# A change to a kernel

A Trainium2 kernel in Tile for eight cores. Each change is traced through the code before it is run; then its result is given, and at the end why.

## The inputs

From the reference program:

~~~python
kernel_name = 'mk_sandwich_d1_jaxref_r4_f4a655'
~~~

The reference program's inputs, by name, type and shape, before any split over the cores:

~~~text
L0_attn_x: bfloat16 [4, 1024, 256]
L0_attn_norm_w: bfloat16 [256]
L0_attn_in_proj_w: bfloat16 [256, 1024]
L0_attn_conv_w: bfloat16 [512, 1, 4]
L0_attn_dt_w: bfloat16 [512, 512]
L0_attn_dt_b: bfloat16 [512]
L0_attn_A_log: bfloat16 [512, 16]
L0_attn_B_w: bfloat16 [512, 16]
L0_attn_C_w: bfloat16 [512, 16]
L0_attn_D_skip: bfloat16 [512]
L0_attn_out_proj_w: bfloat16 [512, 256]
L0_ffn_gate_w: bfloat16 [256, 8]
L0_ffn_Wg: bfloat16 [8, 256, 704]
L0_ffn_Wu: bfloat16 [8, 256, 704]
L0_ffn_Wd: bfloat16 [8, 704, 256]
L0_ffn_Sg: bfloat16 [256, 352]
L0_ffn_Su: bfloat16 [256, 352]
L0_ffn_Sd: bfloat16 [352, 256]
~~~

## The kernel

This version passes the check below.

~~~python
import contextlib
import concourse.bass as bass
import concourse.tile as tile
from concourse import mybir
from concourse.libnrt import (
    PhysicalAddress,
    TRN2_NUM_CORES_PER_NODE,
    get_dma_mask_from_physical,
    logical_to_physical_core_id,
)
from concourse.kernels.custom_comms.operand import DstId, remote_transfer
from concourse.masks import make_identity, make_upper_triangular
F32, F16, BF = mybir.dt.float32, mybir.dt.float16, mybir.dt.bfloat16
ACT = mybir.ActivationFunctionType
OP = mybir.AluOpType
GROUPS = [list(range(8))]
ET = mybir.EngineType
T, D, DI, NS, NE, IM, ISH = 1024, 256, 512, 16, 8, 704, 352
TM = 256
NCH = 4
HC = 128
CAP = 192
NOSLOT = 1000.0
def input_shard_spec():
    return {
        "L0_attn_x": (("core_a", "core_b"), None, None),
        "L0_attn_dt_w": (None, "hbm"),
        "L0_attn_dt_b": ("hbm",),
        "L0_attn_A_log": ("hbm", None),
        "L0_attn_D_skip": ("hbm",),
    }
def core_at(arm, rank):
    base = arm.logical - arm.logical % 8
    return logical_to_physical_core_id((base + rank) % TRN2_NUM_CORES_PER_NODE, arm.node_id_4, trn_type="TRN2")
def kernel(tc, ins, outs):
    nc = tc.nc
    V, S, G, P, Y = nc.vector, nc.scalar, nc.gpsimd, nc.tensor, nc.sync
    I = {k.replace("L0_attn_", "").replace("L0_ffn_", ""): v for k, v in ins.items()}
    out = outs[0]
    pid = Y.partition_id()
    hh = Y.snap(pid % 2)
    own = Y.snap(hh * 256)
    oth = Y.snap(256 - hh * 256)
    es = contextlib.ExitStack()
    with es:
        es.enter_context(tc.manual_schedule(engines={ET.Activation, ET.DVE, ET.PE, ET.Pool, ET.SP}))
        cst = es.enter_context(tc.sbuf_pool(name="cst", bufs=1))
        big = es.enter_context(tc.sbuf_pool(name="big", bufs=1))
        st = es.enter_context(tc.sbuf_pool(name="st", bufs=4))
        dr = es.enter_context(tc.tile_pool(name="dr", bufs=1, space=bass.MemoryType.DRAM))
        pre_stack = contextlib.ExitStack()
        pre = pre_stack.enter_context(tc.sbuf_pool(name="pre", bufs=1))
        xin = pre.tile([128, 8, D], BF, name="xin")
        xsrc = I["x"][0, :, :].rearrange("(n p) d -> p n d", p=128)
        win = pre.tile([128, 2, 1024], BF, name="win")
        wsrc = I["in_proj_w"][:, :].rearrange("(k p) m -> p k m", p=128)
        cw = pre.tile([128, 4, 4], BF, name="cw")
        csrc = I["conv_w"][:, 0, :]
        wdt = pre.tile([128, 4, 256], BF, name="wdt")
        wbc = pre.tile([128, 4, 32], BF, name="wbc")
        wo = cst.tile([128, 4, 256], BF, name="wo")
        alog = pre.tile([128, 2, 16], BF, name="alog")
        S.dma_start(out=xin[:, 0:4, :], in_=xsrc[:, 0:4, :])
        S.dma_start(out=alog[:], in_=I["A_log"][:, :].rearrange("(k p) s -> p k s", p=128))
        HALF = ((0, own), (1, oth))
        for j, o in HALF:
            Y.dma_start(out=win[:, :, 512 + j * 256:512 + (j + 1) * 256], in_=wsrc[:, :, bass.ds(o + 512, 256)])
            Y.dma_start(out=win[:, :, j * 256:(j + 1) * 256], in_=wsrc[:, :, bass.ds(o, 256)])
            Y.dma_start(out=cw[:, 2 * j:2 * j + 2, :], in_=csrc[bass.ds(o, 256), :].rearrange("(k p) c -> p k c", p=128))
        nw = pre.tile([128, 2], BF, name="nw")
        S.dma_start(out=nw[:], in_=I["norm_w"][:].rearrange("(k p) -> p k", p=128))
        S.dma_start(out=xin[:, 4:8, :], in_=xsrc[:, 4:8, :])
        for j, o in HALF:
            sl = slice(2 * j, 2 * j + 2)
            Y.dma_start(out=wbc[:, sl, 0:16], in_=I["B_w"][bass.ds(o, 256), :].rearrange("(k p) c -> p k c", p=128))
            Y.dma_start(out=wbc[:, sl, 16:32], in_=I["C_w"][bass.ds(o, 256), :].rearrange("(k p) c -> p k c", p=128))
            Y.dma_start(out=wdt[:, sl, :], in_=I["dt_w"][bass.ds(o, 256), :].rearrange("(k p) c -> p k c", p=128))
        dtb = pre.tile([1, 256], BF, name="dtb")
        Y.dma_start(out=dtb[:], in_=I["dt_b"][:].rearrange("(o f) -> o f", o=1))
        dsk = pre.tile([128, 2], BF, name="dsk")
        Y.dma_start(out=dsk[:], in_=I["D_skip"][:].rearrange("(k p) -> p k", p=128))
        ident = cst.tile([128, 128], F16, name="ident")
        make_identity(nc, ident[:])
        nhalf = cst.tile([128, 8], F32, name="nhalf")
        G.memset(nhalf[:], -0.5)
        cwf = pre.tile([128, 4, 4], F32, name="cwf")
        cdg = pre.tile([128, 4, 4, 128], F16, name="cdg")
        dskf = pre.tile([128, 2], F32, name="dskf")
        ddg = pre.tile([128, 2, 128], F16, name="ddg")
        nwf = pre.tile([128, 2], F32, name="nwf")
        Aexp = pre.tile([128, 2, 16], F16, name="Aexp")
        adg = pre.tile([128, 2, NS, 128], F16, name="adg")
        wgs = big.tile([128, NE - 1, 2, IM], BF, name="wg")
        wus = big.tile([128, NE - 1, 2, IM], BF, name="wu")
        wg = [wgs[:, e] for e in range(NE - 1)]
        wu = [wus[:, e] for e in range(NE - 1)]
        sg = big.tile([128, 2, ISH], BF, name="sg")
        su = big.tile([128, 2, ISH], BF, name="su")
        sd = big.tile([128, 3, 256], BF, name="sd")
        gw = cst.tile([128, 2, 8], BF, name="gw")
        xo = cst.tile([128, NCH, D], BF, name="xo")
        def load_weights(part):
            if part == 0:
                for j, o in HALF:
                    Y.dma_start(out=wo[:, 2 * j:2 * j + 2, :], in_=I["out_proj_w"][bass.ds(o, 256), :].rearrange("(k p) c -> p k c", p=128))
                Y.dma_start(out=gw[:], in_=I["gate_w"][:, :].rearrange("(k p) e -> p k e", p=128))
                Y.dma_start(out=xo[:], in_=I["x"][0, :, :].rearrange("(c hf p) d -> hf p c d", hf=2, p=128)[bass.ds(hh, 1), :, :, :].rearrange("o p c d -> (o p) c d"))
                Y.dma_start(out=sg[:, :, 0:ISH], in_=I["Sg"][:, :].rearrange("(k p) i -> p k i", p=128))
                Y.dma_start(out=su[:, :, 0:ISH], in_=I["Su"][:, :].rearrange("(k p) i -> p k i", p=128))
                Y.dma_start(out=sd[:, 0:2, :], in_=I["Sd"][0:256, :].rearrange("(k p) d -> p k d", p=128))
                Y.dma_start(out=sd[0:96, 2, :], in_=I["Sd"][256:352, :])
            for e in range(2 * part, min(2 * part + 2, NE - 1)):
                Y.dma_start(out=wg[e], in_=I["Wg"][e].rearrange("(k p) i -> p k i", p=128))
                Y.dma_start(out=wu[e], in_=I["Wu"][e].rearrange("(k p) i -> p k i", p=128))
        ybuf = big.tile([128, 2, NCH, 2, HC], F16, name="ybuf")
        yrecv = big.tile([128, NCH, 2, HC], F16, name="yrecv")
        yown = big.tile([128, NCH, 2, HC], F16, name="yown")
        zT = big.tile([128, 2, 512], F16, name="zT")
        x1 = big.tile([128, NCH, D], F32, name="x1")
        zt = big.tile([128, NCH, D], F16, name="zt")
        mask = big.tile([128, NCH, 8], F16, name="mask")
        comb = big.tile([128, NCH, 8], F16, name="comb")
        posm = big.tile([128, NCH, 8], F16, name="posm")
        flag = big.tile([128, 1], mybir.dt.int32, name="flag")
        iota = cst.tile([128, CAP], F16, name="iota")
        G.iota(iota[:], pattern=[[1, CAP]], base=0, channel_multiplier=0, allow_small_or_imprecise_dtypes=True)
        upper = cst.tile([128, 128], F16, name="upper")
        make_upper_triangular(nc, upper[:], diag=False)
        ones = cst.tile([128, 128], F16, name="ones")
        G.memset(ones[:], 1.0)
        fin = big.tile([128, NCH, D], BF, name="fin")
        hv = V.snap(V.partition_id() % 2)
        def rstd_of(var_ap, eps, n, tag, mul=1.0):
            r = st.tile([128, n], F32, name=tag + str(n))
            V.tensor_scalar(out=r[:], in0=var_ap, scalar1=mul, scalar2=eps, op0=OP.mult, op1=OP.add)
            G.tensor_tensor(out=r[:], in0=r[:], in1=nhalf[:, 0:n], op=OP.pow)
            return r
        def stats(srcs, tag):
            n = len(srcs)
            mv = st.tile([128, n, 2], F32, name=f"mv{tag}{n}")
            s6 = st.tile([128, n, 6], F32, name=f"s6{tag}{n}")
            for i, s in enumerate(srcs):
                V.bn_stats(out=s6[:, i, :], in_=s)
            for i in range(n):
                V.bn_aggr(out=mv[:, i, :], in_=s6[:, i, :])
            return mv
        def neg_mean_r(mv, r, n, tag):
            m = st.tile([128, n], F32, name=f"nm{tag}{n}")
            V.scalar_tensor_tensor(out=m[:], in0=mv[:, :, 0], scalar=-1.0, in1=r[:], op0=OP.mult, op1=OP.mult)
            return m
        def pair_exchange(c0, c1, name):
            dst = yrecv[:, c0:c1].rearrange("p c j t -> p (c j t)")
            with tc.collective(replica_groups=GROUPS, shared_outs=[dst], sems=1, stream=name) as tcc:
                for arm in tc.SwitchCoreId([ET.Pool], n=4 * TRN2_NUM_CORES_PER_NODE):
                    rank = arm.logical % 8
                    ph = core_at(arm, rank ^ 1)
                    pa = PhysicalAddress.from_phys(ph)
                    mask = get_dma_mask_from_physical(arm.pa.phys, ph)
                    src = ybuf[:, (rank ^ 1) % 2, c0:c1].rearrange("p c j t -> p (c j t)")
                    tcc.remote_dma_fused([remote_transfer(dst_ids=[DstId(rid=pa.rid, pnc=pa.pnc)], dma_engine_mask=mask,
                                                          remote_sem=tcc.sems[0].sem, src=src, dst=dst)])
                    tcc.wait_inc(tcc.sems[0], bin(mask).count("1"), acquire=[dst])
            w = (c1 - c0) * 256
            V.tensor_copy(out=yown[:, c0:c1].rearrange("p c j t -> p (c j t)"),
                          in_=ybuf[:].rearrange("p q c j t -> p (q c j t)")[:, bass.ds(hv * 1024 + c0 * 256, w)])
        scan_psum = contextlib.ExitStack()
        pm = scan_psum.enter_context(tc.psum_pool(name="pms", bufs=2))
        pt = scan_psum.enter_context(tc.psum_pool(name="pt", bufs=3))
        py = scan_psum.enter_context(tc.psum_pool(name="py", bufs=1))
        def gate1(cs):
            ps = []
            for i, c in enumerate(cs):
                ptile = pm.tile([128, D], F32, name="px" if i % 2 else "pg")
                for k in range(4):
                    src = yown if k < 2 else yrecv
                    P.matmul(ptile[:], lhsT=src[:, c, k % 2, :], rhs=wo[:, k, :], start=(k == 0), stop=(k == 3))
                ps.append(ptile)
            n = len(cs)
            mv = stats([p[:] for p in ps], "o")
            r = rstd_of(mv[:, :, 1], 1e-5, n, "ro")
            if n > 1:
                nm = neg_mean_r(mv, r, n, "o")
            for i, c in enumerate(cs):
                if n > 1:
                    S.activation(out=x1[:, c, :], in_=ps[i][:], func=ACT.Identity, scale=r[:, i:i + 1], bias=nm[:, i:i + 1])
                else:
                    V.tensor_scalar(out=x1[:, c, :], in0=ps[i][:], scalar1=mv[:, i, 0:1], scalar2=r[:, i:i + 1], op0=OP.subtract, op1=OP.mult)
        def gate1b(cs):
            n = len(cs)
            V.tensor_tensor(out=x1[:, cs[0]:cs[0] + n, :], in0=x1[:, cs[0]:cs[0] + n, :], in1=xo[:, cs[0]:cs[0] + n, :], op=OP.add)
            mv = stats([x1[:, c, :] for c in cs], "z")
            r = rstd_of(mv[:, :, 1], 1e-5, n, "rz")
            return mv, r
        def gate2a(cs, mv, r):
            n = len(cs)
            pl = pm.tile([128, n, 8], F32, name="px")
            if n > 1:
                nm = neg_mean_r(mv, r, n, "z")
            for i, c in enumerate(cs):
                if n > 1:
                    S.activation(out=zt[:, c, :], in_=x1[:, c, :], func=ACT.Identity, scale=r[:, i:i + 1], bias=nm[:, i:i + 1])
                else:
                    V.tensor_scalar(out=zt[:, c, :], in0=x1[:, c, :], scalar1=mv[:, i, 0:1], scalar2=r[:, i:i + 1], op0=OP.subtract, op1=OP.mult)
                pz = pt.tile([128, 2, 128], F16, name="ptr")
                for k in range(2):
                    P.transpose(pz[:, k, :], zt[:, c, k * 128:(k + 1) * 128], ident[:])
                if n > 1:
                    S.activation(out=zT[:, :, c * 128:(c + 1) * 128], in_=pz[:], func=ACT.Copy)
                else:
                    V.tensor_copy(out=zT[:, :, c * 128:(c + 1) * 128], in_=pz[:])
                for k in range(2):
                    P.matmul(pl[:, i, :], lhsT=zT[:, k, c * 128:(c + 1) * 128], rhs=gw[:, k, :], start=(k == 0), stop=(k == 1))
            return pl
        def gate2b(cs, pl):
            n = len(cs)
            c0 = cs[0]
            sl = slice(c0, c0 + n)
            m8 = st.tile([128, n, 8], F32, name=f"m8{n}")
            for i in range(n):
                V.max(out=m8[:, i, :], in_=pl[:, i, :])
            V.tensor_tensor(out=mask[:, sl, :], in0=pl[:], in1=m8[:, :, 1:2].broadcast_to([128, n, 8]), op=OP.is_ge)
            lg = st.tile([128, n, 8], F32, name=f"lg{n}")
            V.tensor_tensor(out=lg[:], in0=pl[:], in1=m8[:, :, 0:1].broadcast_to([128, n, 8]), op=OP.subtract)
            pp = pm.tile([128, n, 8], F32, name="pg")
            for i, c in enumerate(cs):
                P.matmul(pp[:, i, :], lhsT=upper[:], rhs=mask[:, c, :], start=True, stop=(c == 0))
                for q in range(c):
                    P.matmul(pp[:, i, :], lhsT=ones[:], rhs=mask[:, q, :], start=False, stop=(q == c - 1))
            S.activation(out=lg[:], in_=lg[:], func=ACT.Exp)
            m2 = st.tile([128, n, 8], F32, name=f"m2{n}")
            V.tensor_scalar(out=m2[:], in0=mask[:, sl, :], scalar1=-NOSLOT, scalar2=NOSLOT, op0=OP.mult, op1=OP.add)
            V.tensor_tensor(out=posm[:, sl, :], in0=pp[:], in1=m2[:], op=OP.add)
            V.tensor_tensor(out=lg[:], in0=lg[:], in1=mask[:, sl, :], op=OP.mult)
            den = st.tile([128, n, 1], F32, name=f"den{n}")
            V.tensor_reduce(out=den[:], in_=lg[:], axis=mybir.AxisListType.X, op=OP.add)
            V.reciprocal(out=den[:], in_=den[:])
            V.tensor_tensor(out=comb[:, sl, :], in0=lg[:], in1=den[:].broadcast_to([128, n, 8]), op=OP.mult)
        def overflow_flag():
            pn = pm.tile([128, 8], F32, name="pg")
            for q in range(NCH):
                P.matmul(pn[:], lhsT=ones[:], rhs=mask[:, q, :], start=(q == 0), stop=(q == NCH - 1))
            mx = st.tile([128, 1], F32, name="mx")
            V.tensor_reduce(out=mx[:], in_=pn[:], axis=mybir.AxisListType.X, op=OP.max)
            V.tensor_scalar(out=flag[:], in0=mx[:], scalar1=CAP + 0.5, scalar2=None, op0=OP.is_gt)
        with tc.sbuf_pool(name="ph", bufs=1) as ph, tc.sbuf_pool(name="wk1", bufs=2) as wk, tc.sbuf_pool(name="w3", bufs=3) as w3, tc.sbuf_pool(name="wb", bufs=1) as wb:
            xnT = ph.tile([128, 2, T], F16, name="xnT")
            xi = ph.tile([128, 4, 4 + T], F16, name="xi")
            V.memset(xi[:, :, 0:4], 0.0)
            xc = ph.tile([128, 4, NCH, TM], F16, name="xc")
            dts = ph.tile([128, 2, NCH, 3, HC], F16, name="dts")
            us = ph.tile([128, 2, NCH, 2, HC], F16, name="us")
            ucb = {}
            ones16 = ph.tile([16, 128], F32, name="ones16")
            V.memset(ones16[:], 1.0)
            ones1 = ph.tile([1, TM], BF, name="ones1")
            V.memset(ones1[:], 1.0)
            bcd = dr.tile([NCH, 32, TM], F16, name="bcd")
            bbs, cbs, abs_, bus, hls = {}, {}, {}, {}, {}
            def norm_tiles(lo, hi):
                mv = stats([xin[:, t, :] for t in range(lo, hi)], f"p{lo}")
                r2 = rstd_of(mv[:, :, 1], 1e-11, hi - lo, "rp", mul=1.0 + 1e-6)
                return mv, r2
            def xn_part(lo, base, mv, r2):
                ptr = pt.tile([128, 2, 256], F16, name="ptr")
                for t in range(lo, lo + 2):
                    xn = wk.tile([128, D], F16, name="xn")
                    V.tensor_scalar(out=xn[:], in0=xin[:, t, :], scalar1=mv[:, t - base, 0:1], scalar2=r2[:, t - base:t - base + 1], op0=OP.subtract, op1=OP.mult)
                    for k in range(2):
                        P.transpose(ptr[:, k, (t - lo) * 128:(t - lo + 1) * 128], xn[:, k * 128:(k + 1) * 128], ident[:])
                return lo, ptr
            def xn_copy(part, eng):
                lo, ptr = part
                for k in range(2):
                    dst = xnT[:, k, lo * 128:lo * 128 + 256]
                    if eng is S:
                        S.activation(out=dst, in_=ptr[:, k, :], func=ACT.Copy, scale=nwf[:, k:k + 1])
                    else:
                        V.tensor_scalar(out=dst, in0=ptr[:, k, :], scalar1=nwf[:, k:k + 1], scalar2=None, op0=OP.mult)
            def gate(j, t0, n, name, dst):
                pg = (pt if name == "ptr" else pm).tile([128, n], F32, name=name)
                for k in range(2):
                    P.matmul(pg[:], lhsT=win[:, k, 512 + j * 128:512 + (j + 1) * 128], rhs=xnT[:, k, t0:t0 + n], start=(k == 0), stop=(k == 1))
                S.activation(out=dst, in_=pg[:], func=ACT.Silu)
            def inner(j, t0, n, name, src):
                px = pm.tile([128, n], F32, name=name)
                for k in range(2):
                    P.matmul(px[:], lhsT=win[:, k, j * 128:(j + 1) * 128], rhs=xnT[:, k, t0:t0 + n], start=(k == 0), stop=(k == 1))
                V.tensor_tensor(out=xi[:, j, 4 + t0:4 + t0 + n], in0=src, in1=px[:], op=OP.mult)
            def conv(c, j, name):
                t0 = c * TM
                pc = pm.tile([128, TM], F32, name=name)
                for k in range(4):
                    P.matmul(pc[:], lhsT=cdg[:, j, k, :], rhs=xi[:, j, t0 + 1 + k:t0 + 1 + k + TM], start=(k == 0), stop=(k == 3))
                S.activation(out=xc[:, j, c, :].rearrange("p (r k) -> p r k", r=2), in_=pc[:].rearrange("p (k r) -> p r k", r=2), func=ACT.Copy)
            prs, pcs = {}, {}
            def bcproj(c, names):
                pb = pm.tile([32, TM], F32, name=names[0])
                for k in range(4):
                    P.matmul(pb[:], lhsT=wbc[:, k, :], rhs=xc[:, k, c, :], start=(k == 0), stop=(k == 3))
                bc = wk.tile([32, TM], F16, name="bc")
                S.activation(out=bc[:], in_=pb[:], func=ACT.Copy)
                Y.dma_start(out=bcd[c], in_=bc[:])
                pc = pm.tile([16, HC], F32, name=names[1])
                for k in range(4):
                    P.matmul(pc[:], lhsT=wbc[:, k, 16:32], rhs=xc[:, k, c, 0:HC], start=(k == 0), stop=(k == 3))
                ce = wk.tile([16, HC], F32, name="ce")
                S.activation(out=ce[:], in_=pc[:], func=ACT.Copy)
                prs[c] = wk.tile([16, HC], F32, name="pr")
                (V if c == 0 else G).tensor_tensor(out=prs[c][:], in0=bc[0:16, 0:HC], in1=ce[:], op=OP.mult)
            def bcast(c):
                bbs[c] = wb.tile([128, NS, TM], F16, name="bb")
                cbs[c] = wk.tile([128, NS, TM], F16, name="cb")
                step = 8 if c == 0 else 16
                for s0 in range(0, 16, step):
                    Y.dma_start(out=bbs[c][:, s0:s0 + step, :], in_=bcd[c, s0:s0 + step, :].partition_broadcast(128))
                Y.dma_start(out=cbs[c][:], in_=bcd[c, 16:32, :].partition_broadcast(128))
            pds = {}
            def dt_mm(c, j, name):
                pd = pm.tile([128, TM], F32, name=name)
                for k in range(4):
                    P.matmul(pd[:], lhsT=wdt[:, k, j * 128:(j + 1) * 128], rhs=xc[:, k, c, :], start=(k == 0), stop=False)
                P.matmul(pd[:], lhsT=dtb[0:1, j * 128:(j + 1) * 128], rhs=ones1[:], start=False, stop=True)
                sp = wk.tile([128, TM], F32, name="sp")
                pds[c, j] = pd, sp
                S.activation(out=sp[:], in_=pd[:], func=ACT.Abs)
            def dt_log(c, j):
                pd, sp = pds[c, j]
                S.activation(out=sp[:], in_=sp[:], func=ACT.Exp, scale=-1.0)
                S.activation(out=sp[:], in_=sp[:], func=ACT.Ln, bias=1.0)
            def dt_max(c, j):
                pd, sp = pds[c, j]
                V.scalar_tensor_tensor(out=dts[:, j, c, 0:2, :].rearrange("p r k -> p (r k)"), in0=pd[:], scalar=0.0, in1=sp[:], op0=OP.max, op1=OP.add)
                V.tensor_tensor(out=dts[:, j, c, 2, :], in0=dts[:, j, c, 0, :], in1=dts[:, j, c, 1, :], op=OP.add)
            def u_mul(c, j):
                V.tensor_tensor(out=us[:, j, c].rearrange("p r k -> p (r k)"), in0=dts[:, j, c, 0:2, :].rearrange("p r k -> p (r k)"), in1=xc[:, j, c, :], op=OP.mult)
            def u_cb(c, name):
                pcb = pm.tile([128, HC], F32, name=name)
                P.matmul(pcb[:], lhsT=ones16[:], rhs=prs[c][:], start=True, stop=True)
                ucb[c] = wk.tile([128, 2, HC], F16, name="ucb")
                V.tensor_tensor(out=ucb[c][:], in0=us[:, :, c, 0, :], in1=pcb[:].unsqueeze(1).broadcast_to([128, 2, HC]), op=OP.mult)
            def exps(u, s0, s1):
                i, j = u // 2, u % 2
                if s0 == 0:
                    abs_[u] = w3.tile([128, 3, NS, HC], F16, name="ab")
                for s in range(s0, s1):
                    pe = pt.tile([128, 3, HC], F32, name="ptr")
                    P.matmul(pe[:].rearrange("p r k -> p (r k)"), lhsT=adg[:, j, s, :], rhs=dts[:, j, i].rearrange("p r k -> p (r k)"), start=True, stop=True)
                    S.activation(out=abs_[u][:, :, s, :], in_=pe[:], func=ACT.Exp, scale=-1.0)
            def bmul(u, s0=0, s1=NS):
                i, j = u // 2, u % 2
                if s0 == 0:
                    bus[u] = wb.tile([128, 2, NS, HC], F16, name="bu")
                for r in range(2):
                    V.tensor_tensor(out=bus[u][:, r, s0:s1, :], in0=us[:, j, i, r, :].unsqueeze(1).broadcast_to([128, s1 - s0, HC]), in1=bbs[i][:, s0:s1, r * HC:(r + 1) * HC], op=OP.mult)
            def tmul(u, s0=0, s1=NS):
                V.tensor_tensor(out=bus[u][:, 0, s0:s1, :], in0=bus[u][:, 0, s0:s1, :], in1=abs_[u][:, 1, s0:s1, :], op=OP.mult)
            def first(u, s0=0, s1=NS):
                if u >= 2:
                    if s0 == 0:
                        hls[u, "p"] = wk.tile([128, NS, 1], F16, name="hp")
                    V.tensor_tensor(out=hls[u, "p"][:, s0:s1, :], in0=abs_[u][:, 2, s0:s1, 0:1], in1=hls[u - 2][:, s0:s1, :], op=OP.mult)
                V.memset(abs_[u][:, 2, s0:s1, 0:1], 0.0)
            pbs = {}
            def bb(u, q):
                px = pm.tile([128, 4, HC], F32, name="px")
                pf = px[:].rearrange("p s k -> p (s k)")
                ss = slice(4 * q, 4 * q + 4)
                P.matmul(pf, lhsT=ident[:], rhs=bus[u][:, 1, ss, :].rearrange("p s k -> p (s k)"), start=True, stop=False)
                if u >= 2:
                    P.matmul(px[:, :, 0:1], lhsT=ident[:], rhs=hls[u, "p"][:, ss, :], start=False, stop=False)
                P.matmul(pf, lhsT=ident[:], rhs=bus[u][:, 0, ss, :].rearrange("p s k -> p (s k)"), start=False, stop=True)
                pbs[u, q] = pf
            def scan(u, q):
                ap = abs_[u][:, 2, 4 * q:4 * q + 4, :].rearrange("p s k -> p (s k)")
                V.tensor_tensor_scan(out=ap, data0=ap, data1=pbs[u, q], initial=0.0, op0=OP.mult, op1=OP.add)
                if q == 3 and u < 2 * NCH - 2:
                    hls[u] = wk.tile([128, NS, 1], F16, name=f"hl{u % 2}")
                    V.tensor_copy(out=hls[u][:], in_=abs_[u][:, 2, :, HC - 1:HC])
            def gmul(u, eng, s0=0, s1=NS):
                eng.tensor_tensor(out=abs_[u][:, 0, s0:s1, :], in0=abs_[u][:, 0, s0:s1, :], in1=cbs[u // 2][:, s0:s1, 0:HC], op=OP.mult)
            def ceven(u, eng, s0=0, s1=NS):
                a = abs_[u]
                if u < 2:
                    eng.memset(a[:, 0, s0:s1, 0:1], 0.0)
                else:
                    eng.tensor_tensor(out=a[:, 0, s0:s1, 0:1], in0=a[:, 0, s0:s1, 0:1], in1=hls[u - 2][:, s0:s1, :], op=OP.mult)
                eng.tensor_tensor(out=a[:, 0, s0:s1, 1:HC], in0=a[:, 0, s0:s1, 1:HC], in1=a[:, 2, s0:s1, 0:HC - 1], op=OP.mult)
            def codd(u, s0=0, s1=NS):
                V.tensor_tensor(out=abs_[u][:, 1, s0:s1, :], in0=abs_[u][:, 2, s0:s1, :], in1=cbs[u // 2][:, s0:s1, HC:TM], op=OP.mult)
            def ysum_parts(u):
                c, j = u // 2, u % 2
                pyt = []
                def head():
                    pyt.append(py.tile([128, TM], F32, name="py0"))
                    P.matmul(pyt[0][:], lhsT=ddg[:, j, :], rhs=xc[:, j, c, :], start=True, stop=False)
                    P.matmul(pyt[0][:, 0:HC], lhsT=ident[:], rhs=ucb[c][:, j, :], start=False, stop=False)
                def part(s0):
                    for s in range(s0, s0 + 4):
                        P.matmul(pyt[0][:].rearrange("p (r k) -> p r k", r=2), lhsT=ident[:], rhs=abs_[u][:, 0:2, s, :], start=False, stop=(s == NS - 1))
                def tail():
                    for q in range(2):
                        S.activation(out=ybuf[:, q, c, j, :].rearrange("p (k r) -> p r k", r=2), in_=pyt[0][:].rearrange("p (r q k) -> p q r k", r=2, q=2)[:, q], func=ACT.Copy)
                return [head] + [lambda s0=s0: part(s0) for s0 in range(0, NS, 4)] + [tail]
            def run(steps):
                for f in steps:
                    f()
            def weave(u, others, begin=0, per=1):
                k = 0
                for s in range(begin, NS):
                    exps(u, s, s + 1)
                    if s > begin + 1:
                        for f in others[k:k + per]:
                            f()
                        k += per
                run(others[k:])
            for q in range(14):
                warm = pm.tile([128, 512], F32, name="px")
                P.matmul(warm[:], lhsT=ident[:], rhs=ident[:].unsqueeze(1).broadcast_to([128, 4, 128]), start=True, stop=True)
            NLE = "natural_log_exp_and_others"
            mv0, r0 = norm_tiles(0, 4)
            S.preload_act_table_set(NLE)
            S.activation(out=Aexp[:], in_=alog[:], func=ACT.Exp)
            junk = st.tile([128, 8], F32, name="junk")
            S.activation(out=junk[:], in_=nhalf[:], func=ACT.Silu)
            V.tensor_copy(out=nwf[:], in_=nw[:])
            def junk_mm(n):
                for q in range(n):
                    warm = pm.tile([128, 512], F32, name="px")
                    P.matmul(warm[:], lhsT=ident[:], rhs=ident[:].unsqueeze(1).broadcast_to([128, 4, 128]), start=True, stop=True)
            sA = zt
            sB = [zT[:, 0, :], zT[:, 1, :]] + [yown[:].rearrange("p c j t -> p (c j t)")[:, q * 512:(q + 1) * 512] for q in range(2)]
            xn_copy(xn_part(0, 0, mv0, r0), S)
            xp = xn_part(2, 0, mv0, r0)
            junk_mm(3)
            V.tensor_copy(out=cwf[:], in_=cw[:])
            for j in range(4):
                if j < 2:
                    for k in range(4):
                        V.tensor_scalar(out=cdg[:, j, k, :], in0=ident[:], scalar1=cwf[:, j, k:k + 1], scalar2=None, op0=OP.mult)
                else:
                    G.tensor_tensor(out=cdg[:, j], in0=ident[:].unsqueeze(1).broadcast_to([128, 4, 128]), in1=cwf[:, j, :].unsqueeze(2).broadcast_to([128, 4, 128]), op=OP.mult)
            xn_copy(xp, V)
            sgs = [wk.tile([128, TM], F16, name=f"sg{j % 2}") for j in range(4)]
            for j in range(4):
                gate(j, 0, TM, "pg", sgs[j][:])
                inner(j, 0, TM, "px", sgs[j][:])
            for j in range(4):
                gate(j, 256, 256, "ptr", sA[:, j, :])
            mv1, r1 = norm_tiles(4, 8)
            for j in range(2):
                for q in range(2):
                    G.tensor_tensor(out=adg[:, j, q * 8:q * 8 + 8], in0=ident[:].unsqueeze(1).broadcast_to([128, 8, 128]),
                                    in1=Aexp[:, j, q * 8:q * 8 + 8].unsqueeze(2).broadcast_to([128, 8, 128]), op=OP.mult)
            for j in range(4):
                conv(0, j, "px" if j % 2 else "pg")
            xn_copy(xn_part(4, 4, mv1, r1), V)
            bcproj(0, ("pg", "px"))
            bcast(0)
            xn_copy(xn_part(6, 4, mv1, r1), V)
            S.preload_act_table_set(NLE)
            dt_mm(0, 0, "pg")
            dt_log(0, 0)
            dt_mm(0, 1, "px")
            dt_max(0, 0)
            u_mul(0, 0)
            load_weights(0)
            load_weights(1)
            exps(0, 0, 3)
            dt_log(0, 1)
            for j in range(4):
                inner(j, 256, 256, "pg", sA[:, j, :])
            def chain(q):
                bmul(0, 4 * q, 4 * q + 4)
                tmul(0, 4 * q, 4 * q + 4)
                first(0, 4 * q, 4 * q + 4)
            def cd_steps(c):
                steps = [lambda j=j: conv(c, j, "pg") for j in range(4)]
                return steps + [lambda: bcproj(c, ("pg", "pg")), lambda: dt_mm(c, 0, "pg"), lambda: dt_log(c, 0), lambda: dt_mm(c, 1, "pg"), lambda: dt_log(c, 1)]
            def cd_end(c):
                for j in range(2):
                    dt_max(c, j)
                    u_mul(c, j)
                u_cb(c, "pg")
            def mix(a, b):
                for k in range(max(len(a), len(b))):
                    run(a[k:k + 1] + b[k:k + 1])
            exps(0, 3, 8)
            chain(0)
            bb(0, 0)
            chain(1)
            exps(0, 8, 12)
            bb(0, 1)
            scan(0, 0)
            chain(2)
            exps(0, 12, 16)
            bb(0, 2)
            scan(0, 1)
            chain(3)
            bb(0, 3)
            scan(0, 2)
            dt_max(0, 1)
            gmul(0, G)
            scan(0, 3)
            ceven(0, G)
            codd(0)
            u_mul(0, 1)
            u_cb(0, "px")
            mix([lambda s0=s0: exps(1, s0, s0 + 2) for s0 in range(0, 16, 2)], cd_steps(1))
            bcast(1)
            V.tensor_copy(out=dskf[:], in_=dsk[:])
            for j in range(2):
                V.tensor_scalar(out=ddg[:, j, :], in0=ident[:], scalar1=dskf[:, j:j + 1], scalar2=None, op0=OP.mult)
            bmul(1)
            tmul(1)
            first(1)
            gmul(1, G)
            cd_end(1)
            exps(2, 0, 8)
            gb = lambda j, h: gate(j, 512 + h * 256, 256, "ptr", sB[j][:, h * 256:(h + 1) * 256])
            xb = lambda j, h: inner(j, 512 + h * 256, 256, "pg", sB[j][:, h * 256:(h + 1) * 256])
            U = 2 * NCH
            for u in range(1, U):
                i = u // 2
                c = i + 1
                ys = ysum_parts(u - 1)
                more = u + 1 < U
                bb(u, 0)
                bb(u, 1)
                scan(u, 0)
                if more:
                    exps(u + 1, 8, 10)
                bb(u, 2)
                scan(u, 1)
                if u in (2, 3):
                    xb(0, u - 2)
                    xb(1, u - 2)
                if more:
                    exps(u + 1, 10, 12)
                bb(u, 3)
                scan(u, 2)
                if u in (2, 3):
                    xb(2, u - 2)
                    xb(3, u - 2)
                scan(u, 3)
                if more:
                    ceven(u, G)
                    codd(u)
                    exps(u + 1, 12, 16)
                    if u == 1:
                        mix([lambda q=q: gb(q % 4, q // 4) for q in range(8)], ys)
                        S.preload_act_table_set(NLE)
                    elif u in (2, 4):
                        mix(cd_steps(c), ys)
                        bcast(c)
                        load_weights(i + 1)
                    else:
                        run(ys)
                    bmul(u + 1)
                    tmul(u + 1)
                    first(u + 1)
                    gmul(u + 1, G)
                    if u in (2, 4):
                        cd_end(c)
                    if u + 2 < U:
                        exps(u + 2, 0, 8)
                else:
                    run(ys)
                if u == 6:
                    pair_exchange(0, 3, "pairA")
            u = U - 1
            gate1([0, 1, 2])
            ceven(u, G, 10, 16)
            ceven(u, V, 0, 10)
            codd(u)
            run(ysum_parts(u))
            mvz, rz = gate1b([0, 1, 2])
            plA = gate2a([0, 1, 2], mvz, rz)
            gate2b([0, 1, 2], plA)
        pre_stack.close()
        scan_psum.close()
        pm = es.enter_context(tc.psum_pool(name="pm", bufs=2))
        pt = es.enter_context(tc.psum_pool(name="ptf", bufs=2))
        py = es.enter_context(tc.psum_pool(name="pyf", bufs=1))
        fw = es.enter_context(tc.sbuf_pool(name="fw", bufs=1))
        fk = es.enter_context(tc.sbuf_pool(name="fk", bufs=2))
        wd = fw.tile([128, NE, 6, 256], BF, name="wd")
        pmat = fw.tile([128, NCH, NE * CAP], F16, name="pmat")
        pwt = fw.tile([128, NCH, NE * CAP], F16, name="pwt")
        NT = NE * CAP // 128
        pT = fw.tile([128, NT, 512], F16, name="pT")
        dS = fw.tile([128, NT, D], F16, name="dS")
        ovf = fw.tile([128, NCH, D], F16, name="ovf")
        hbs = fw.tile([128, 3, 512], BF, name="hbs")
        every = fw.tile([128, NCH, 7, D], BF, name="every")
        for ws, n in ((wg, "Wg"), (wu, "Wu")):
            wl = fw.tile([128, 2, IM], BF, name=n)
            ws.append(wl[:])
        def build_p(t):
            pv = pmat[:, t, :].rearrange("p (e s) -> p e s", e=NE)
            for eng, a, b in ((V, 0, 2), (V, 2, NE)):
                eng.tensor_tensor(out=pv[:, a:b, :], in0=iota[:].unsqueeze(1).broadcast_to([128, b - a, CAP]),
                                  in1=posm[:, t, a:b].unsqueeze(2).broadcast_to([128, b - a, CAP]), op=OP.is_equal)
        def build_pw(t):
            pv = pmat[:, t, :].rearrange("p (e s) -> p e s", e=NE)
            wv = pwt[:, t, :].rearrange("p (e s) -> p e s", e=NE)
            G.tensor_tensor(out=wv, in0=pv, in1=comb[:, t, :].unsqueeze(2).broadcast_to([128, NE, CAP]), op=OP.mult)
        def glu(W1, W2, xk, n, dst, dims):
            ms = [(m, min(128, dims - m * 128)) for m in range((dims + 127) // 128)]
            per = 2 if 2 * n <= 512 else 1
            for a in range(0, len(ms), per):
                grp = ms[a:a + per]
                pg = pm.tile([128, per, n], F32, name="pg")
                pu = pm.tile([128, per, n], F32, name="px")
                for w, ps in ((W1, pg), (W2, pu)):
                    for i, (m, M) in enumerate(grp):
                        for k in range(2):
                            P.matmul(ps[0:M, i, :], lhsT=w[:, k, m * 128:m * 128 + M], rhs=xk(k), start=(k == 0), stop=(k == 1))
                sl = fk.tile([128, per, n], F32, name="sl" if n == CAP else "slw")
                full = [i for i, (m, M) in enumerate(grp) if M == 128]
                rest = [(i, M) for i, (m, M) in enumerate(grp) if M < 128]
                parts = ([(slice(0, len(full)), 128)] if full else []) + [(slice(i, i + 1), M) for i, M in rest]
                for si, M in parts:
                    S.activation(out=sl[0:M, si, :], in_=pg[0:M, si, :], func=ACT.Silu)
                    V.tensor_tensor(out=dst[0:M, a + si.start:a + si.stop, :], in0=sl[0:M, si, :], in1=pu[0:M, si, :], op=OP.mult)
        pair_exchange(3, 4, "pairB")
        build_p(0)
        glu(sg[:], su[:], lambda k: zT[:, k, 0:384], 384, hbs[:, :, 0:384], ISH)
        build_p(1)
        gate1([3])
        for ws, n in ((wg, "Wg"), (wu, "Wu")):
            Y.dma_start(out=ws[NE - 1], in_=I[n][NE - 1].rearrange("(k p) i -> p k i", p=128))
        V.memset(wd[0:1, 0, 0, 0:1], 0.0)
        for e in range(NE):
            Y.dma_start(out=wd[:, e, 0:5, :], in_=I["Wd"][e, 0:640, :].rearrange("(k p) d -> p k d", p=128))
            Y.dma_start(out=wd[0:64, e, 5, :], in_=I["Wd"][e, 640:704, :])
        mvz, rz = gate1b([3])
        build_p(2)
        plB = gate2a([3], mvz, rz)
        gate2b([3], plB)
        build_p(3)
        overflow_flag()
        G.memset(ovf[:], 0.0)
        glu(sg[:], su[:], lambda k: zT[:, k, 384:512], 128, hbs[:, :, 384:512], ISH)
        for t in range(NCH):
            build_pw(t)
        def send(cc, t):
            for arm in tc.SwitchCoreId([ET.Pool], n=4 * TRN2_NUM_CORES_PER_NODE):
                rank = arm.logical % 8
                p0 = core_at(arm, 0)
                if rank == 0:
                    if t == 0:
                        cc.wait_entry_barrier(synchronizes=[every[:]])
                    inc = sum(bin(get_dma_mask_from_physical(core_at(arm, q), p0)).count("1") for q in range(1, 8))
                    cc.wait_inc(cc.sems[t], inc, acquire=[every[:, t]])
                else:
                    pa = PhysicalAddress.from_phys(p0)
                    cc.remote_dma_fused([remote_transfer(dst_ids=[DstId(rid=pa.rid, pnc=pa.pnc)], dma_engine_mask=get_dma_mask_from_physical(arm.pa.phys, p0),
                                                         remote_sem=cc.sems[t].sem, src=fin[:, t, :], dst=every[:, t, rank - 1, :])])
            with tc.If(pid == 0):
                ov = out[:, t * 256:(t + 1) * 256, :].rearrange("b (hf p) d -> p hf b d", hf=2)
                Y.dma_start(out=ov[:, 0, 0], in_=fin[:, t, :])
                Y.dma_start(out=ov[:, 0, 1:4], in_=every[:, t, 1:7:2, :])
                Y.dma_start(out=ov[:, 1, 0:4], in_=every[:, t, 0:7:2, :])
        with tc.collective(replica_groups=GROUPS, shared_outs=[every[:]], sems=NCH, stream="fin") as cc:
            xgs, hbe = {}, {}
            def gather(e):
                px = pt.tile([128, 2, CAP], F32, name="ptr")
                for k in range(2):
                    for t in range(NCH):
                        P.matmul(px[:, k, :], lhsT=zt[:, t, k * 128:(k + 1) * 128], rhs=pmat[:, t, e * CAP:(e + 1) * CAP], start=(t == 0), stop=(t == NCH - 1))
                xgs[e] = fk.tile([128, 2, CAP], F16, name="xg")
                S.activation(out=xgs[e][:], in_=px[:], func=ACT.Copy)
            def expert(e):
                hbe[e] = fk.tile([128, 6, CAP], BF, name="hb")
                glu(wg[e], wu[e], lambda k: xgs[e][:, k, :], CAP, hbe[e], IM)
            def transp(j):
                ptp = pt.tile([128, 512], F16, name="ptr")
                for t in range(NCH):
                    P.transpose(ptp[:, t * 128:(t + 1) * 128], pwt[:, t, j * 128:(j + 1) * 128], ident[:])
                S.activation(out=pT[:, j, :], in_=ptp[:], func=ACT.Copy)
            def down(e):
                segs = [(0, 128), (128, 64)] if e % 2 == 0 else [(0, 64), (64, 128)]
                for s0, w in segs:
                    g = e * CAP + s0
                    j, o = g // 128, g % 128
                    if o == 0:
                        cur[0] = py.tile([128, D], F32, name=f"py{j % 2}")
                    pdn = cur[0]
                    for m in range(6):
                        K = min(128, IM - m * 128)
                        P.matmul(pdn[o:o + w, :], lhsT=hbe[e][0:K, m, s0:s0 + w], rhs=wd[0:K, e, m, :], start=(m == 0), stop=(m == 5))
                    if o + w == 128:
                        S.activation(out=dS[:, j, :], in_=pdn[:], func=ACT.Copy)
            cur = [None]
            gather(0)
            gather(1)
            for e in range(NE):
                expert(e)
                if e + 2 < NE:
                    gather(e + 2)
                if e > 0:
                    down(e - 1)
                if e >= 2:
                    transp(2 * e - 4)
                    transp(2 * e - 3)
            down(NE - 1)
            full = nc.values_load(flag[0:1, 0:1], engines=[ET.PE, ET.Activation, ET.DVE], min_val=0, max_val=1)
            with tc.If(full > 0):
                cov = fw.tile([128, NCH, 8], F16, name="cov")
                V.tensor_scalar(out=cov[:], in0=posm[:], scalar1=CAP - 0.5, scalar2=None, op0=OP.is_gt)
                V.tensor_tensor(out=cov[:], in0=cov[:], in1=comb[:], op=OP.mult)
                combT = fw.tile([8, 512], F16, name="combT")
                pcT = pt.tile([8, 512], F16, name="ptr")
                for c in range(NCH):
                    P.transpose(pcT[:, c * 128:(c + 1) * 128], cov[:, c, :], ident[:])
                V.tensor_copy(out=combT[:], in_=pcT[:])
                sel = fw.tile([8, 8, 128], F16, name="sel")
                V.tensor_copy(out=sel[:], in_=ident[0:8, 0:8].unsqueeze(2).broadcast_to([8, 8, 128]))
                acc = [(py if t < 2 else pt).tile([128, D], F32, name=f"py{t}" if t < 2 else "ptr") for t in range(4)]
                for e in range(NE):
                    hb = fw.tile([128, 6, 512], BF, name="hbd")
                    xs = fw.tile([128, 2, 512], F16, name="xs")
                    pcb = pm.tile([128, 512], F32, name="px")
                    P.matmul(pcb[:], lhsT=sel[:, e, :], rhs=combT[:], start=True, stop=True)
                    V.tensor_tensor(out=xs[:], in0=zT[:], in1=pcb[:].unsqueeze(1).broadcast_to([128, 2, 512]), op=OP.mult)
                    for m in range(6):
                        M = min(128, IM - m * 128)
                        pg = pm.tile([128, 512], F32, name="pg")
                        pu = pm.tile([128, 512], F32, name="px")
                        for k in range(2):
                            P.matmul(pg[0:M], lhsT=wg[e][:, k, m * 128:m * 128 + M], rhs=zT[:, k, :], start=(k == 0), stop=(k == 1))
                        for k in range(2):
                            P.matmul(pu[0:M], lhsT=wu[e][:, k, m * 128:m * 128 + M], rhs=xs[:, k, :], start=(k == 0), stop=(k == 1))
                        sl = fw.tile([128, 512], F32, name="sld")
                        S.activation(out=sl[0:M], in_=pg[0:M], func=ACT.Silu)
                        V.tensor_tensor(out=hb[0:M, m, :], in0=sl[0:M], in1=pu[0:M], op=OP.mult)
                    for m in range(6):
                        M = min(128, IM - m * 128)
                        for t in range(4):
                            P.matmul(acc[t][:], lhsT=hb[0:M, m, t * 128:(t + 1) * 128], rhs=wd[0:M, e, m, :], start=(e == 0 and m == 0), stop=(e == NE - 1 and m == 5))
                for t in range(4):
                    V.tensor_copy(out=ovf[:, t, :], in_=acc[t][:])
            for t in range(NCH):
                po = pm.tile([128, D], F32, name="pg" if t % 2 else "px")
                P.matmul(po[:], lhsT=ident[:], rhs=ovf[:, t, :], start=True, stop=False)
                for m in range(3):
                    K = min(128, ISH - m * 128)
                    P.matmul(po[:], lhsT=hbs[0:K, m, t * 128:(t + 1) * 128], rhs=sd[0:K, m, :], start=False, stop=False)
                for j in range(NT):
                    P.matmul(po[:], lhsT=pT[:, j, t * 128:(t + 1) * 128], rhs=dS[:, j, :], start=False, stop=(j == NT - 1))
                mv = stats([po[:]], "f")
                r = rstd_of(mv[:, :, 1], 1e-5, 1, "rf")
                nm = neg_mean_r(mv, r, 1, "f")
                f = fk.tile([128, D], F32, name="f")
                S.activation(out=f[:], in_=po[:], func=ACT.Identity, scale=r[:, 0:1], bias=nm[:, 0:1])
                V.tensor_tensor(out=fin[:, t, :], in0=f[:], in1=x1[:, t, :], op=OP.add)
                send(cc, t)
~~~

## The check

Each version is built for the chip and then run in the instruction-level simulator with its race detector on. The run must end, and the outputs must be finite and agree with the reference within bounds. A version can fail by a data race, a semaphore race, a deadlock, NaN or inf, wrong values, a read of memory that it has not written, or a refusal by the build. The simulator fills memory that was never written with NaN and refuses most reads of bytes that still belong to an earlier tile. Tile gives a tile its slot at its first write; tiles of one tag take their slots in the order in which the code first writes them, while other ready work may be reordered; a deadlock over slots is found when the kernel is built. The race detector takes semaphore waits and drains, with what follows from them, as order. Queue order serves between TensorE's matmuls and transposes, except in the row-tile case below; on another engine it does not order a compute instruction's write after an earlier compute instruction's read, whatever the distance. It also counts as data races, when nothing orders them, two engines on one PSUM bank and 32-partition quadrant, reads included; two matmuls from different row tiles of one tiling mode into one bank and quadrant; and two Pool instructions in which different Q7 cores both read or both write the same 16 partitions, the cores being counted from each operand's start partition. A wait on an engine's compute instruction covers its earlier compute instructions. Most reads of SBUF or PSUM bytes last written under another tensor's name are refused, padding included.

## Change 1, to the kernel above

~~~diff
--- before.py
+++ after.py
@@ -305,8 +305,7 @@
                     P.matmul(pc[:], lhsT=wbc[:, k, 16:32], rhs=xc[:, k, c, 0:HC], start=(k == 0), stop=(k == 3))
                 ce = wk.tile([16, HC], F32, name="ce")
                 S.activation(out=ce[:], in_=pc[:], func=ACT.Copy)
-                prs[c] = wk.tile([16, HC], F32, name="pr")
-                (V if c == 0 else G).tensor_tensor(out=prs[c][:], in0=bc[0:16, 0:HC], in1=ce[:], op=OP.mult)
+                prs[c] = bc, ce
             def bcast(c):
                 bbs[c] = wb.tile([128, NS, TM], F16, name="bb")
                 cbs[c] = wk.tile([128, NS, TM], F16, name="cb")
@@ -334,8 +333,11 @@
             def u_mul(c, j):
                 V.tensor_tensor(out=us[:, j, c].rearrange("p r k -> p (r k)"), in0=dts[:, j, c, 0:2, :].rearrange("p r k -> p (r k)"), in1=xc[:, j, c, :], op=OP.mult)
             def u_cb(c, name):
+                bc, ce = prs[c]
+                pr = wk.tile([16, HC], F32, name="pr")
+                V.tensor_tensor(out=pr[:], in0=bc[0:16, 0:HC], in1=ce[:], op=OP.mult)
                 pcb = pm.tile([128, HC], F32, name=name)
-                P.matmul(pcb[:], lhsT=ones16[:], rhs=prs[c][:], start=True, stop=True)
+                P.matmul(pcb[:], lhsT=ones16[:], rhs=pr[:], start=True, stop=True)
                 ucb[c] = wk.tile([128, 2, HC], F16, name="ucb")
                 V.tensor_tensor(out=ucb[c][:], in0=us[:, :, c, 0, :], in1=pcb[:].unsqueeze(1).broadcast_to([128, 2, HC]), op=OP.mult)
             def exps(u, s0, s1):
@@ -453,16 +455,18 @@
                                     in1=Aexp[:, j, q * 8:q * 8 + 8].unsqueeze(2).broadcast_to([128, 8, 128]), op=OP.mult)
             for j in range(4):
                 conv(0, j, "px" if j % 2 else "pg")
-            xn_copy(xn_part(4, 4, mv1, r1), V)
             bcproj(0, ("pg", "px"))
             bcast(0)
-            xn_copy(xn_part(6, 4, mv1, r1), V)
             S.preload_act_table_set(NLE)
+            xp = xn_part(4, 4, mv1, r1)
             dt_mm(0, 0, "pg")
             dt_log(0, 0)
             dt_mm(0, 1, "px")
+            xn_copy(xp, V)
+            xp = xn_part(6, 4, mv1, r1)
             dt_max(0, 0)
             u_mul(0, 0)
+            xn_copy(xp, V)
             load_weights(0)
             load_weights(1)
             exps(0, 0, 3)
@@ -475,7 +479,7 @@
                 first(0, 4 * q, 4 * q + 4)
             def cd_steps(c):
                 steps = [lambda j=j: conv(c, j, "pg") for j in range(4)]
-                return steps + [lambda: bcproj(c, ("pg", "pg")), lambda: dt_mm(c, 0, "pg"), lambda: dt_log(c, 0), lambda: dt_mm(c, 1, "pg"), lambda: dt_log(c, 1)]
+                return steps + [lambda: bcproj(c, ("pg", "pg")), lambda: dt_mm(c, 0, "pg"), lambda: dt_mm(c, 1, "pg"), lambda: dt_log(c, 0), lambda: dt_log(c, 1), lambda: bcast(c)]
             def cd_end(c):
                 for j in range(2):
                     dt_max(c, j)
@@ -484,6 +488,8 @@
             def mix(a, b):
                 for k in range(max(len(a), len(b))):
                     run(a[k:k + 1] + b[k:k + 1])
+            def decays(u, s0, s1):
+                return [lambda s=s: exps(u, s, s + 1) for s in range(s0, s1)]
             exps(0, 3, 8)
             chain(0)
             bb(0, 0)
@@ -496,75 +502,75 @@
             bb(0, 2)
             scan(0, 1)
             chain(3)
+            exps(1, 0, 3)
             bb(0, 3)
             scan(0, 2)
             dt_max(0, 1)
             gmul(0, G)
             scan(0, 3)
             ceven(0, G)
-            codd(0)
             u_mul(0, 1)
-            u_cb(0, "px")
-            mix([lambda s0=s0: exps(1, s0, s0 + 2) for s0 in range(0, 16, 2)], cd_steps(1))
-            bcast(1)
             V.tensor_copy(out=dskf[:], in_=dsk[:])
             for j in range(2):
                 V.tensor_scalar(out=ddg[:, j, :], in0=ident[:], scalar1=dskf[:, j:j + 1], scalar2=None, op0=OP.mult)
+            exps(1, 3, 16)
+            run(cd_steps(1))
             bmul(1)
+            codd(0)
             tmul(1)
             first(1)
             gmul(1, G)
-            cd_end(1)
-            exps(2, 0, 8)
+            u_cb(0, "px")
             gb = lambda j, h: gate(j, 512 + h * 256, 256, "ptr", sB[j][:, h * 256:(h + 1) * 256])
             xb = lambda j, h: inner(j, 512 + h * 256, 256, "pg", sB[j][:, h * 256:(h + 1) * 256])
             U = 2 * NCH
+            ahead = 0
             for u in range(1, U):
-                i = u // 2
-                c = i + 1
+                c = u // 2 + 1
                 ys = ysum_parts(u - 1)
                 more = u + 1 < U
                 bb(u, 0)
                 bb(u, 1)
                 scan(u, 0)
-                if more:
-                    exps(u + 1, 8, 10)
+                if u in (1, 3, 5):
+                    cd_end((u + 1) // 2)
+                ex = decays(u + 1, ahead, 16) if more else []
+                run(ex[0:3])
                 bb(u, 2)
                 scan(u, 1)
                 if u in (2, 3):
                     xb(0, u - 2)
                     xb(1, u - 2)
-                if more:
-                    exps(u + 1, 10, 12)
+                run(ex[3:6])
                 bb(u, 3)
                 scan(u, 2)
                 if u in (2, 3):
                     xb(2, u - 2)
                     xb(3, u - 2)
                 scan(u, 3)
+                mix(ex[6:9], ys[0:3])
+                mix(ex[9:12], ys[3:])
+                ahead = 0
                 if more:
                     ceven(u, G)
                     codd(u)
-                    exps(u + 1, 12, 16)
                     if u == 1:
-                        mix([lambda q=q: gb(q % 4, q // 4) for q in range(8)], ys)
+                        run(ex[12:])
+                        for q in range(8):
+                            gb(q % 4, q // 4)
                         S.preload_act_table_set(NLE)
                     elif u in (2, 4):
-                        mix(cd_steps(c), ys)
-                        bcast(c)
-                        load_weights(i + 1)
+                        mix(cd_steps(c), ex[12:])
+                        load_weights(c)
                     else:
-                        run(ys)
+                        run(ex[12:])
                     bmul(u + 1)
                     tmul(u + 1)
                     first(u + 1)
                     gmul(u + 1, G)
-                    if u in (2, 4):
-                        cd_end(c)
-                    if u + 2 < U:
-                        exps(u + 2, 0, 8)
-                else:
-                    run(ys)
+                    if u + 2 < U and u not in (2, 4):
+                        ahead = 3
+                        exps(u + 2, 0, ahead)
                 if u == 6:
                     pair_exchange(0, 3, "pairA")
             u = U - 1
~~~

### Trace

1. The diff, hunk by hunk.
- `bcproj`: the `pr` product is dropped; `prs[c]` becomes the pair `bc, ce` (pool `wk`, bufs 2).
- `u_cb`: allocates `pr`, multiplies on V, then feeds the `ones16` matmul.
- Prelude: the two `xn_part`/`xn_copy` pairs (tag `ptr`, 3 bufs; writes `xnT`) move among `dt_mm(0, *)` and `dt_max(0, 0)`.
- `cd_steps`: both `dt_mm` come before both `dt_log`, and `bcast(c)` is appended.
- `decays`: new helper, one `exps` call per state.
- Block for u = 0: `exps(1, 0, 3)` is inserted after `chain(3)`; `codd(0)`, `u_cb(0)`, the rest of `exps(1)` and `cd_steps(1)` move; `cd_end(1)` and `exps(2, 0, 8)` leave.
- Loop: `cd_end` moves to u = 1, 3, 5 after `scan(u, 0)`; decays are cut in threes (`ex`), `ys` is mixed with them, and `ahead` is 0 or 3.

2. `pr`, `bc`, `ce`. `bc` of c = 0 is written by S in `bcproj(0)` and now read last by `u_cb(0)`. `bcproj(1)` takes the second slot. `bcproj(2)`, at u = 2, needs the first slot, whose readers (the DMA to `bcd[0]` and `u_cb(0)`) are earlier in the code. `ce` follows the same count. The operands `bc[0:16, 0:HC]` and `ce[:]` are SBUF tiles starting at partition 0, so both inputs of the V multiply lie in one quadrant. This closes.

3. Prelude. `xn_part(4, ...)` writes `ptr`, which V copies to `xnT[:, k, 512:768]`. First readers are `gb` at u = 1 and `xb` at u = 2. `inner(j, 256, ...)` reads only `xnT` columns 256 to 511, written by the earlier `xn_copy(xp, V)`. Two live `ptr` tiles at most fit three slots. `xn_part` does V work then PE transposes, and neither waits on `dt_mm`. This closes.

4. `pg` slots under the new `cd_steps`. Does holding two `pd` tiles starve another `pg` user? For c = 1 the order is four convs, `pb`, `pc`, then `pd(1,0)` and `pd(1,1)`. Both slots stay held until `dt_max(1, 0)` and `dt_max(1, 1)` in `cd_end(1)`. Between these the code uses `px` in `u_cb(0, "px")` and `bb`, and `ptr` in `exps`. `cd_end` asks for `pg` in `u_cb(c, "pg")` only after both `dt_max`. For c = 2 the hold runs from u = 2 to u = 3; the `xb` calls at u = 3 come after `cd_end(2)`. For c = 3 there is no `xb` at u = 5. The `sp` tag has two slots: `sp(1,0)` waits for `dt_max(0, 0)` and `sp(1,1)` for `dt_max(0, 1)`, both earlier. No cycle.

5. `bb`, one slot in `wb`. `bcast(1)` comes before `bmul(1)`, which still reads `bbs[0]`. The SP queue waits for that V read. `bmul(1)` needs `us[:, 1, 0]`, `bbs[0]` and the `bu` slot, released by the matmuls of `bb(0, 3)`; none of these waits for `bbs[1]`. No cycle through SP.

6. `ab`, three slots. `abs_[3]` is first written by `exps(3, 0, 3)` at the end of u = 1 and needs `abs_[0]` finished: `ys` of u - 1 = 0 runs in the two `mix` calls before that. `abs_[4]` starts at u = 3 and needs `ysum_parts(1)`, run at u = 2. `abs_[7]` starts at the end of u = 5 after `ysum_parts(4)`. Counts: u = 1 has 16 decays, cut 3+3+3+3+4; u = 2 has 13, cut 3+3+3+3+1; u = 6 has 13; u = 7 has none and its `ys` still runs all six parts. All states are covered.

7. Sources of the decays in the loop. `exps(2)` at u = 1 reads `dts[:, 0, 1]`, written in `cd_end(1)`, which stands before `run(ex[0:3])`. `exps(3, 0, 3)` reads `dts[:, 1, 1]`, same place. `exps(4)` at u = 3 follows `cd_end(2)`, and `exps(6)` at u = 5 follows `cd_end(3)`. `bmul(2)` and `bmul(4)` read `us` after the same calls. These close.

8. Sources of the decays before the loop. `exps(u, ...)` sets `i, j = u // 2, u % 2` and multiplies with `rhs=dts[:, j, i]`. For the inserted `exps(1, 0, 3)`, i = 0 and j = 1, so three matmuls read `dts[:, 1, 0]`, all 3 × 128 F16 columns on 128 partitions. Who writes them? Only `dt_max(c, j)` writes `dts`, and for this block it must be `dt_max(0, 1)`. The prelude calls `dt_mm(0, 1, "px")`, `dt_max(0, 0)` and later `dt_log(0, 1)`; there is no earlier `dt_max(0, 1)`.

The order in the new text is `chain(3)`, `exps(1, 0, 3)`, `bb(0, 3)`, `scan(0, 2)`, `dt_max(0, 1)`. So the read stands before the only write.

9. Can the write still come first? Dependencies are taken from the order of the code, so `dt_max(0, 1)` is a write after the PE read and is made to wait for it. All five engines are also under `tc.manual_schedule`. Swapping the two would break a recorded write-after-read edge. Is the area written under the same name by some other line? `dts` is allocated once in `ph` with bufs 1 and has no memset; `dt_max(0, 0)` covers only j = 0. Hence `dts[:, 1, 0]` has no written byte when the matmul reads it.

10. What follows. The old code began `exps(1, ...)` after `dt_max(0, 1)`. Now states 0 to 2 of unit 1 see NaN filler: the `adg` product is NaN, `ACT.Exp` writes it into `abs_[1][:, :, 0:3, :]`, and `tmul(1)`, `scan(1, 0)` and the y sums would carry it to the output. `exps(1, 3, 16)` stands after `dt_max(0, 1)` and is sound, but it does not rewrite states 0 to 2.

11. Remaining places. `codd(0)` after `bmul(1)` reads scanned `abs_[0][:, 2]` and `cbs[0]`, both written earlier, and precedes `ysum_parts(0)`. `u_cb(0)` reads `us[:, :, 0, 0, :]` after both `u_mul(0, *)`. `ddg` is written before `ysum_parts(0)`. `conv(2)` at u = 2 follows the four `xb(j, 0)`, and `conv(3)` at u = 4 those of u = 3. No further fault appears.

12. Weighing. No slot cycle, bank conflict or unordered pair was found. One fault is certain on every schedule: the matmuls of `exps(1, 0, 3)` read `dts[:, 1, 0]` before `dt_max(0, 1)` first writes it. The first event is the read of never-written memory; NaN on the way is its consequence and the nearest alternative label. The forecast is a failure by a read of unwritten memory.

Verdict before the run: it reads memory that it has not written, or goes out of bounds (chance of passing: 3 in 100).

### Result

The version read memory that it had not written, or went out of bounds.

~~~text
concourse.bass_interp.WorkerFailure: Worker process crashed during simulation: 1 (exit code 1), 2 (exit code 1), 3 (exit code 1), 4 (exit code 1), 5 (exit code 1), 6 (exit code 1), 7 (exit code 1), 8 (exit code 1)
Worker 1 raised RuntimeError: Attempt to read data for sbuf tensor dts_208 (id: 49) accessed memory that's uninitialized
(The other workers' errors are in this exception's `raised`, and on stderr.)
~~~

## Trying a fix

Step 8 found this fault: the uninitialized `dts_208` that worker 1 reports, in a run where workers 1 to 8 crashed, is `dts[:, 1, 0]`, read by `exps(1, 0, 3)`. A repair must put `dt_max(0, 1)` first; moving that call keeps the early decays.

~~~diff
--- before.py
+++ after.py
@@ -503,8 +503,8 @@
             scan(0, 1)
             chain(3)
+            dt_max(0, 1)
             exps(1, 0, 3)
             bb(0, 3)
             scan(0, 2)
-            dt_max(0, 1)
             gmul(0, G)
             scan(0, 3)
~~~

`dt_max(0, 1)` now writes all three parts of `dts[:, 1, 0]` before the first matmul that reads them. Its inputs come from `dt_mm(0, 1, "px")` and `dt_log(0, 1)`, both earlier, and it frees a `px` slot sooner. The vector engine needs nothing from `exps(1, 0, 3)` or `bb(0, 3)` to reach it, so no cycle appears. The remaining risk is a second fault later in the reordered loop that the crash hid; the slot counts there close. Chance of passing: 88 in 100.

The patched version passed the check.

The pass, which was not on a chip, confirms that `dts[:, 1, 0]` is written before its first read, and the check reported no later fault. The patch cures the fault and keeps the early decays. `bb(0, 3)` on the tensor engine now stands behind matmuls of `exps(1, 0, 3)` that wait for `dt_max(0, 1)`. Moving `exps(1, 0, 3)` below the old place of `dt_max(0, 1)` would also supply the order.

## Why change 1 failed

The rule comes from the check: a matmul's read of memory that was never written is refused. The code order fixes read before write, since the later write depends on the earlier read.

The kernel before the change also had `dt_max(0, 1)` after `scan(0, 2)`, but its first `exps(1, ...)` stood in the `mix` call after that.

On a chip (not run) the three states would take whatever bytes SBUF held, so the decays, and the outputs built on them, would be wrong.

The trace in hindsight. Steps 8 and 9 decided it. Recounted against the code, the decay cuts of step 6 hold: 3+3+3+3+4 at u = 1, 13 at u = 2 and u = 6.

Two statements do not hold. Step 4 says that `ptr` is used in `exps` between the two `dt_mm(1, *)` and `cd_end(1)`: no `exps` stands there, since `exps(1, 3, 16)` comes before `run(cd_steps(1))` and `run(ex[0:3])` after `cd_end(1)`; its conclusion about `pg` is not touched. Step 10 says that "states 0 to 2 of unit 1 see NaN filler": this was not reached, since the simulator refuses the read itself.

The failing version was built and reached the simulation, so the build found no deadlock over the slots of steps 4 to 6. Its run ended at the refused read, which left the loop sources of step 7 untested in it. The patched version has the same lines there, and its pass settles them for the simulator.

To carry over. When a producer-consumer pipeline is rescheduled by moving a call such as `exps(u, ...)` earlier, work out its indices and find the calls that first write the bytes of the slice it reads; together they must cover it, and they must stand earlier in the code.
